# A change to a kernel

A Trainium2 kernel in raw Bass. Each change is traced through the code before it is run; then its result is given, and at the end why.

## The inputs

The reference program's inputs, by name, type and shape:

~~~text
L0_attn_inputs_embeds: float32 [8, 256, 128]
L0_attn_Wqkv: float32 [12, 384, 128]
L0_attn_bqkv: float32 [12, 384]
L0_attn_Wproj: float32 [12, 128, 128]
L0_attn_bproj: float32 [12, 128]
L0_ffn_q_w: float32 [128, 128]
L0_ffn_k_w: float32 [128, 128]
L0_ffn_v_w: float32 [128, 128]
L0_ffn_out_w: float32 [128, 128]
L0_ffn_gate_w: float32 [128, 128]
L0_ffn_gate_b: float32 [128]
L0_ffn_scale_w: float32 [16, 8]
L0_ffn_n1_g: float32 [128]
L0_ffn_n1_b: float32 [128]
L0_ffn_n2_g: float32 [128]
L0_ffn_n2_b: float32 [128]
L0_ffn_moe_gate_w: float32 [128, 8]
L0_ffn_moe_gate_b: float32 [8]
L0_ffn_w1: float32 [8, 128, 256]
L0_ffn_b1: float32 [8, 256]
L0_ffn_ln_g: float32 [8, 256]
L0_ffn_ln_b: float32 [8, 256]
L0_ffn_w2: float32 [8, 256, 128]
L0_ffn_b2: float32 [8, 128]
L0_ffn_res_scale: float32 [8]
~~~

## The kernel

This version passes the check below. Parts that the changes do not touch are left out, as marked.

~~~python
import numpy as np
import concourse.bass as bass
from concourse import mybir
from concourse.alu_op_type import AluOpType as ALU
from contextlib import ExitStack
fp32 = mybir.dt.float32
bf16 = mybir.dt.bfloat16
u32 = mybir.dt.uint32
ACT = mybir.ActivationFunctionType
AX = mybir.AxisListType
P = 128
B, T, C = 8, 256, 128
TT = T // P
NT = B * TT
# ... lines 15 to 17 left out
E, F = 8, 256
# ... lines 19 to 21 left out
QW = P // Q4
EPS = 1e-5
# ... lines 24 to 31 left out
def build(nc, x_d, lw_d, lb_d, fw, consts, out_d):
    ctx = ExitStack()
    with ctx:
        def sb(name, shape, dt=fp32):
            return ctx.enter_context(nc.sbuf_tensor(name, shape, dt))
        def sem(name):
            return ctx.enter_context(nc.semaphore(name))
        X = sb("X", [P, B, TT, C])
# ... lines 40 to 80 left out
        X2 = sb("X2", [P, NT, C])
# ... lines 82 to 90 left out
        ROWS = sb("ROWS", [P, 4, C])
        MG = sb("MG", [P, E])
        ER = sb("ER", [P, 3, E])
        NH = sb("NH", [P, NT])
        ST, MV, VE, RS = sb("ST", [P, NT, 6]), sb("MV", [P, NT, 2]), sb("VE", [P, NT]), sb("RS", [P, NT])
# ... lines 96 to 102 left out
        ACC = late_piece(NT * C).rearrange("p (n c) -> p n c", n=NT)
# ... lines 104 to 110 left out
        LNW = sb("LNW", [P, 2, FC, E])
        B1F = TH[0:3].rearrange("p n c -> p (n c)")
        TAKE = PT[0:3].rearrange("p a b c -> p (a b c)")
        B2F = X2[0:3, 0:E].rearrange("p n c -> p (n c)")
# ... lines 115 to 119 left out
        NB = sb("NB", [P, NT])
# ... lines 121 to 195 left out
        s_mv = sem("mean_variance_ready")
        s_ve = sem("variance_plus_eps_ready")
        s_rs = sem("rstd_ready")
# ... lines 199 to 215 left out
        s_mxd = sem("max_scores_done")
        s_max = sem("maxima_taken")
        s_mt = sem("maxima_transposed")
        s_sha = sem("shift_part_1")
        s_shb = sem("shift_rest_1")
        s_shc = sem("shift_part_2")
        s_shd = sem("shift_part_3")
        s_shs = [sem(f"shifts_stored_{u}") for u in range(2)]
        s_shl = [sem(f"shifts_loaded_{u}") for u in range(2)]
        s_qk = sem("scores_done")
        s_exp = sem("exponentials_ready")
        s_vs = sem("batch_values_ready")
        s_pv = sem("pv_done")
        s_ot = sem("outputs_copied")
        s_tr = sem("outputs_transposed")
        s_rc = sem("sums_inverted")
        s_on = sem("outputs_normalised")
        s_we = sem("expert_weights_loaded")
        s_eb = sem("expert_biases_loaded")
        s_zb = sem("expert_bias_steps")
        s_gbh = sem("half_gate_bias_ready")
        s_ott = sem("normalised_outputs_transposed")
        s_otc = sem("transposed_outputs_copied")
        s_gt = sem("gate_done")
        s_tg = sem("gate_tanh")
        s_og = sem("gated_outputs_ready")
# ... lines 242 to 247 stand in the diff
        s_lg = sem("logits_done")
        s_rch = sem("routing_steps")
        s_ed = sem("second_weight_exponential")
        s_oh = sem("routing_ready")
        s_zf = sem("sorted_rows_cleared")
        s_vsz = sem("values_cleared")
        s_sc = sem("slot_constants_loaded")
        s_pre = sem("tile_sums_doubled")
        s_rk = sem("ranks_done")
        s_slot = sem("slots_ready")
        s_te = sem("tile_experts_ready")
        s_sct = sem("x2_scattered")
        s_xs = [sem(f"sorted_x2_loaded_{u}") for u in range(2)]
        s_xst = sem("sorted_x2_transposed")
        s_xsc = sem("sorted_x2t_copied")
        s_h1 = sem("hidden_done")
        s_st2 = sem("hidden_statistics_taken")
        s_mv2 = sem("hidden_mean_variance")
        s_ve2 = sem("hidden_variance_plus_eps")
        s_rs2 = sem("hidden_rstd")
        s_nrm = sem("hidden_normalised")
        s_td = sem("hidden_transposed")
        s_gl = sem("gelu_ready")
        s_y = sem("expert_output_done")
        s_yc = sem("expert_output_copied")
        s_ys = [sem(f"sorted_outputs_stored_{u}") for u in range(2)]
        s_got = [sem(f"outputs_gathered_{u}") for u in range(4)]
        s_nb0 = sem("mean_times_rstd")
# ... lines 276 to 287 stand in the diff
                skip_runtime_bounds_check_because="it counts E - 2 comparisons")[1]
        def alone(engine, semaphore, value):
            engine.wait_ge(semaphore, value)
            engine.nop(nofuse=True)
        XN = X[:].rearrange("p b t c -> p (b t) c")
        cols = lambda i: slice(4 * P * i, 4 * P * (i + 1))
        flat = lambda ap: ap.rearrange("p a c -> p (a c)")
        XTF = XT[:].rearrange("p b t -> p (b t)")
        SROW = 3 * QW
        KEXP, KMAX = SROW + 3, 2 * QW + HD
        @block.sync
        def _(sp):
            sp.dma_start(AVG[:], consts["avg"]).then_inc(s_const, 16)
            for i in range(4):
                sp.dma_start(X[:, 2 * i:2 * i + 2], x_d[2 * i:2 * i + 2].rearrange("b (p t) c -> p b t c", t=TT)).then_inc(s_x[i // 2], 16)
            sp.dma_start(IDN[:], consts["ident"]).then_inc(s_const, 16)
            sp.dma_start(MASK[:], consts["mask"]).then_inc(s_const, 16)
            sp.dma_start(DIAG[:], consts["diag"]).then_inc(s_const, 16)
            sp.dma_start(B1F, fw["b1"].broadcast_to([3, E * F])).then_inc(s_eb, 16)
            sp.dma_start(ALF[:], consts["alf"]).then_inc(s_eb, 16)
            sp.dma_start(B2F, fw["b2"].broadcast_to([3, E * C])).then_inc(s_eb, 16)
            for u in range(2):
                sp.dma_start(WL[:, u, 0:WCOLS], lw_d[u]).then_inc(s_w[u], 16)
                sp.dma_start(BR[:, u, :], lb_d[u:u + 1, :].broadcast_to([B, 2 * C])).then_inc(s_w[u], 16)
            sp.wait_ge(s_vsz, 1)
            sp.dma_start(xs_d.rearrange("(p n) c -> p (n c)", p=P), VS[:].rearrange("p a b c d -> p (a b c d)")[:, 0:NS * C]).then_inc(s_zf, 16)
# ... lines 314 to 316 left out
            with sp.Fori(0, L // 2 - 1) as i:
                for u in range(2):
                    sp.wait_ge(s_mean, 2 * i + u + 2)
                    sp.dma_start(WL[:, u, 0:WCOLS], lw_d[bass.ds(2 * i + u + 2, 1)].rearrange("l p c -> p (l c)")).then_inc(s_w[u], 16)
                    sp.dma_start(BR[:, u, :], lb_d[bass.ds(2 * i + u + 2, 1), :].broadcast_to([B, 2 * C])).then_inc(s_w[u], 16)
# ... lines 322 to 326 left out
            sp.dma_start(ROWS[:], fw["rows"].broadcast_to([P, 4 * C]).rearrange("p (r c) -> p r c", r=4)).then_inc(s_we, 16)
            sp.dma_start(ER[:], fw["er"].broadcast_to([P, 3 * E]).rearrange("p (r c) -> p r c", r=3)).then_inc(s_we, 16)
# ... lines 329 to 332 left out
            def store_parts(half):
                sp.wait_ge(s_k3, (1, 4)[half])
                t = (slice(0, 2 * T), slice(2 * T, B * T))[half]
# ... lines 336 to 339 left out
            def load_queries(n, slot):
                q = scq[:, :, :, bass.ds(n * T, T)].rearrange("s h d t -> s d h t")
                row = 0
                for part, times in ((0, 3), (1, 2), (2, 1)):
                    for _ in range(times):
                        sp.dma_start(QS[HD * row:HD * (row + 1), slot], q[part]).then_inc(s_stk[slot], 16)
                        row += 1
            def load_keys(n, slot):
                k = sck[:, :, :, bass.ds(n * T, T)].rearrange("h s d t -> (s d) h t")
                row = 0
                for parts in (3, 2, 1):
                    sp.dma_start(KS[HD * row:HD * (row + parts), slot], k[0:HD * parts]).then_inc(s_stk[slot], 16)
                    row += parts
            def store_shift(n, slot, half):
                heads = slice(half * H // 2, (half + 1) * H // 2)
                sp.wait_ge(s_shd, 2 * n + half + 1)
                sp.dma_start(scm[slot, :, heads, :].rearrange("s h (q t) -> (h q) s t", q=TT), SH[:, half]).then_inc(s_shs[half], 16)
            def load_shift(n, slot, half):
                heads = slice(half * H // 2, (half + 1) * H // 2)
# ... lines 359 to 389 left out
            sp.dma_start(SLOT_CONSTS, consts["slots"].broadcast_to([P, E * NT + E * E + NX])).then_inc(s_sc, 16)
# ... lines 391 to 406 left out
            for i in range(4):
                sp.wait_ge(s_fo, i + 1)
                sp.dma_start(out_d[2 * i:2 * i + 2].rearrange("b (p t) c -> p b t c", t=TT),
                             ACC[:, 4 * i:4 * i + 4].rearrange("p (b t) c -> p b t c", t=TT)).then_inc(s_out, 16)
            sp.wait_ge(s_out, 64)
        @block.gpsimd
        def _(pool):
            nc.gpsimd.memset(VS[:], 0.0).then_inc(s_vsz, 1)
            nc.gpsimd.memset(KV[:], 0.0).then_inc(s_zero, 1)
            nc.gpsimd.memset(V8[:], 0.0).then_inc(s_zero, 1)
            pool.wait_ge(s_const, 64)
            nc.gpsimd.tensor_copy(RT[:], IDN[:].unsqueeze(1).broadcast_to([P, B, C])).then_inc(s_zero, 1)
            nc.gpsimd.tensor_copy(IA[:, 1], IDN[:].unsqueeze(1).broadcast_to([P, B, C])).then_inc(s_zero, 1)
            for a in (ONE3, B1P, B2P):
                nc.gpsimd.memset(a[:], 0.0).then_inc(s_zb, 1)
            pool.wait_ge(s_zb, 3)
            nc.gpsimd.memset(ONE3[0:3, :], 1.0).then_inc(s_zb, 1)
            pool.wait_ge(s_eb, 48)
            done = 4
            for full, parts in ((B1F, B1P), (B2F, B2P)):
                for r in range(3):
                    nc.gpsimd.tensor_copy(parts[0:3], full).then_inc(s_zb, 1)
                    done += 1
                    if r < 2:
                        pool.wait_ge(s_zb, done)
                        nc.gpsimd.tensor_scalar(TAKE[:, 0:full.shape[1]], parts[0:3], ALF[:, r:r + 1], None, ALU.mult).then_inc(s_zb, 1)
                        pool.wait_ge(s_zb, done + 1)
                        nc.gpsimd.tensor_tensor(full, full, TAKE[:, 0:full.shape[1]], ALU.add).then_inc(s_zb, 1)
                        pool.wait_ge(s_zb, done + 2)
                        done += 2
            nc.gpsimd.memset(NH[:], -0.5).then_inc(s_stk0, 1)
            nc.gpsimd.memset(VT[:, NT:], 0.0).then_inc(s_stk0, 1)
            nc.gpsimd.memset(STK[:].bitcast(u32), 0).then_inc(s_stk0, 1)
            pool.wait_ge(s_zf, 48)
            nc.gpsimd.memset(VS[:, :, :, :, HD:HD + 1], 1.0).then_inc(s_stk0, 1)
# ... lines 442 to 461 stand in the diff
                nc.gpsimd.tensor_tensor(k, k, KP[:, 0, c], ALU.subtract).then_inc(s_k1r, 1)
                pool.wait_ge(s_k2, i + 1)
                nc.gpsimd.tensor_tensor(KP[:, 2, c], k, KP[:, 1, c], ALU.subtract).then_inc(s_k3, 1)
            def batch_values(b, slot):
                nc.gpsimd.tensor_copy(VS[:, slot, :, :, 0:HD], VT[:, bass.ds(b * TT, TT)]).then_inc(s_vs, 1)
            def shift_parts(n, half, first=False):
                m = 2 * n + half
                pool.wait_ge(s_shb, m + 1)
                if not first:
                    alone(pool, s_shs[half], 16 * n)
                else:
                    pool.wait_ge(s_vs, NSLOT)
                nc.gpsimd.tensor_copy(SH[:, half, 1], SHF[:, half]).then_inc(s_shc, 1)
                pool.wait_ge(s_shc, m + 1)
                nc.gpsimd.tensor_tensor(SH[:, half, 2], SHF[:, half], SH[:, half, 1], ALU.subtract).then_inc(s_shd, 1)
            pool.wait_ge(s_vt, 4)
            for b in range(NSLOT):
                batch_values(b, b)
            for half in range(2):
                shift_parts(0, half, True)
            def pool_step(i, c):
                b = NSLOT * i + c
                if c > 0:
                    pool.wait_ge(s_pv, 8 * b)
                    alone(pool, s_shd, 2 * b + 2)
                    batch_values(b + 2, (c + 2) % NSLOT)
                    pool.wait_ge(s_vs, b + 3)
                for half in range(2):
                    shift_parts(b + 1, half)
            pool_step(0, 0)
# ... lines 492 to 504 stand in the diff
                nc.gpsimd.indirect_dma_start(xs_d, bass.IndirectOffsetOnAxis(SLOTI[:, n:n + 1], 0), X2[:, n, :], None).then_inc(s_sct, 16)
            def hidden_rstd(m, u):
                alone(pool, s_mv2, m + 1)
                nc.gpsimd.tensor_scalar(VE2[:, u], MV2[:, u, :, 1], EPS, None, ALU.add).then_inc(s_ve2, 1)
                alone(pool, s_ve2, m + 1)
                nc.gpsimd.tensor_tensor(RS2[:, u], VE2[:, u], NH[:, 0:2], ALU.pow).then_inc(s_rs2, 1)
            with pool.Fori(0, NPAIR // 2) as i:
                for u in range(2):
                    hidden_rstd(2 * i + u, u)
            hidden_rstd(NPAIR - 1, 0)
# ... lines 515 to 532 stand in the diff
            gather(1)
            late_rstd(0)
            gather(2)
            late_rstd(1)
            gather(3)
            for k in range(2, 8):
                late_rstd(k)
        @block.tensor
        def _(pe):
            mm = nc.tensor.matmul
            pe.wait_ge(s_const, 64)
            for g in range(2):
                pe.wait_ge(s_x[g], 32)
                for t in range(TT):
                    last = mm(batches(bank(g, 0)), AVG[:], X[:, GB * g:GB * (g + 1), t, :], start=t == 0, stop=t == TT - 1)
                last.then_inc(s_mrow, 1)
                for b in range(GB):
                    for t in range(TT):
                        last = mm(bank(g, 1)[:, b:b + 1], X[:, GB * g + b, t, :], AVG[:, 0:1], start=t == 0, stop=t == TT - 1)
                last.then_inc(s_mcol, 1)
            for g in range(2):
                pe.wait_ge(s_xc, 2 * g + 2)
                for b in range(GB):
                    xb = X[:, GB * g + b]
                    for t in range(TT):
                        last = mm(bank(g, 2)[:, b * C:(b + 1) * C], xb[:, t, :], xb[:, t, :], start=t == 0, stop=t == TT - 1)
# ... lines 559 to 574 left out
            def pe_layer(i, u, first=False, final=False):
# ... lines 576 to 588 left out
                for g in range(2):
                    pe.wait_ge(s_pc, 2 * l + g + 1)
                    pe.wait_ge(s_v8, 2 * l + g + 1)
                    for q in range(Q4):
                        quad = slice(QW * q, QW * (q + 1))
                        out = bank(g, 2)[quad, 0:GB * QW].rearrange("p (b j) -> p b j", b=GB)
                        mm(out, W[:, CKT + QW * q:CKT + QW * (q + 1)], GV[:, GB * g:GB * (g + 1), quad], start=True, stop=False)
                        last = mm(out, KV[:, quad], V8[:, GB * g:GB * (g + 1), quad], start=False, stop=True)
# ... lines 597 to 661 left out
            def turn_x1(i):
                pe.wait_ge(s_x1[i % 2], i // 2 + 1)
                for k in range(4):
                    last = nc.tensor.transpose(PS[:, i, k * P:(k + 1) * P], XN[:, 4 * i + k, :], IDN[:])
# ... lines 666 to 748 left out
            def x2_turned(i):
                pe.wait_ge(s_x2, i + 1)
                for k in range(4):
                    last = nc.tensor.transpose(PS[:, i, k * P:(k + 1) * P], X2[:, 4 * i + k, :], IDN[:])
# ... lines 753 to 758 left out
            def pe_step(i, c, first=False, last=False, beside={}):
                b, r = NSLOT * i + c, c % NSLOT
                for j in range(8):
# ... lines 762 to 776 left out
                    elif not first:
# ... lines 778 to 878 left out
        @block.scalar
        def _(act):
# ... lines 881 to 890 left out
                    act.wait_ge(s_p, 2 * l + g + 1)
                    copy(GV[:, GB * g:GB * (g + 1), :], batches(bank(g, 0))).then_inc(s_pc, 1)
                for g in range(0 if first else 2):
                    act.wait_ge(s_r, 2 * l + g - 1)
                    copy(RT[:, GB * g:GB * (g + 1), :], batches(bank(g, 3))).then_inc(s_rt, 1)
                for g in range(2):
                    act.wait_ge(s_b, 2 * l + g + 1)
                    copy(BT[:, GB * g:GB * (g + 1), :].rearrange("p (k b) c -> p k (b c)", k=2),
                         PS[:, 4 * g:4 * g + 2, 0:2 * BQ]).then_inc(s_bt, 1)
                for g in range(0 if final else 2):
                    act.wait_ge(s_u, 2 * l + g + 1)
                    copy(U[:, GB * g:GB * (g + 1), :], batches(bank(g, 3))).then_inc(s_uc, 1)
            act_layer(0, 0, first=True)
            act_layer(0, 1)
            with act.Fori(0, L // 2 - 2) as i:
                for u in range(2):
                    act_layer(i + 1, u)
            act_layer(L // 2 - 1, 0)
            act_layer(L // 2 - 1, 1, final=True)
            act.wait_ge(s_ms, 1)
            for i in (1, 3):
                act.wait_ge(s_h, i + 1)
                for b in (2 * i, 2 * i + 1):
                    o = nc.scalar.activation(flat(HT)[:, b * T:(b + 1) * T], PS[:, i, (b % 2) * T:(b % 2 + 1) * T],
                                             ACT.Identity, bias=MSUM[:, b:b + 1])
                o.then_inc(s_hta, 1)
# ... lines 917 to 923 stand in the diff
                                             scale=RS[:, n:n + 1], bias=NB[:, n:n + 1])
                o.then_inc(s_x1[1], 1)
                act.wait_ge(s_x1t, i + 1)
                copy(XTF[:, cols(i)], PS[:, i, :]).then_inc(s_xtc, 1)
            def keys_scaled(i):
                act.wait_ge(s_kd, i + 1)
                nc.scalar.activation(flat(KF)[:, cols(i)], PS[:, i, :], ACT.Copy, scale=SCALE).then_inc(s_kf, 1)
                act.wait_ge(s_kf, i + 1)
                copy(KP[:, 0, cols(i)], flat(KF)[:, cols(i)]).then_inc(s_k1, 1)
            def tanh_scale(i):
                act.wait_ge(s_z, i + 1)
                nc.scalar.activation(flat(TH[:])[:, cols(i)], PS[:, 4 + i, :], ACT.Tanh, scale=0.5).then_inc(s_th, 1)
            def key_part_2(i):
                act.wait_ge(s_k1r, i + 1)
                copy(KP[:, 1, cols(i)], flat(KF)[:, cols(i)]).then_inc(s_k2, 1)
            def query_part_1(i):
                act.wait_ge(s_qs, i + 1)
                copy(QP[:, 0, cols(i)], flat(QF)[:, cols(i)]).then_inc(s_q1, 1)
            def query_part_2(i):
                act.wait_ge(s_q1r, i + 1)
                copy(QP[:, 1, cols(i)], flat(QF)[:, cols(i)]).then_inc(s_q2, 1)
            keys_scaled(0)
            tanh_scale(0)
            key_part_2(0)
            query_part_1(0)
            keys_scaled(1)
            query_part_2(0)
            tanh_scale(1)
            keys_scaled(2)
            for i in range(1, 4):
                key_part_2(i)
                query_part_1(i)
                if i < 3:
                    tanh_scale(i + 1)
                query_part_2(i)
                if i == 1:
                    keys_scaled(3)
            def copy_out(b, g, slot):
                act.wait_ge(s_pv, 8 * b + 2 * g + 2)
                copy(OTS[:, slot, g, :], PS[:, 6, 0:T]).then_inc(s_ot, 1)
            def gate_tanh(i):
                if i == 0:
# ... lines 966 to 971 stand in the diff
            def act_step(i, c, first=False, beside={}):
                b, r = NSLOT * i + c, c % NSLOT
                for j in range(8):
                    for k in (0, 1):
                        act.wait_ge(s_qk, 16 * b + 2 * j + k + 1)
                        if not (first and j < 2):
                            act.wait_ge(s_pv, 8 * b + j - 1)
                        nc.scalar.activation(PT[:, (2 * j + k) % 4], PS[:, 4 + k, :].rearrange("p (h t) -> p h t", h=2),
                                             ACT.Exp).then_inc(s_exp, 1)
                    if j % 2 == 0 and j > 0:
                        copy_out(b, j // 2 - 1, r)
                    elif j == 0 and not first:
                        copy_out(b - 1, 3, (c - 1) % NSLOT)
                    for work, n in beside.get(j, ()):
                        work(n)
            act_step(0, 0, first=True)
            with act.Fori(0, 2) as i:
                for u in range(3):
# ... lines 990 to 997 stand in the diff
            nc.scalar.activation(R1[5][:], R1[4][:], ACT.Exp).then_inc(s_ed, 1)
            def gelu(m, u, x):
                alone(act, s_td, m + 1)
                for k in range(2):
                    for c in range(FC):
                        o = nc.scalar.activation(GT[:, u, c, k * P:(k + 1) * P], PS[:, 2 + u, (2 * c + k) * P:(2 * c + k + 1) * P], ACT.Gelu,
                                                 scale=LNW[:, 0, c, bass.ds(x[k], 1)], bias=LNW[:, 1, c, bass.ds(x[k], 1)])
                o.then_inc(s_gl, 1)
            def copy_output(h, u, m):
                act.wait_ge(s_ys[u], 16 * h + 16)
                act.wait_ge(s_y, m + 1)
                copy(YS[:, u].rearrange("p k c -> p (k c)"), PS[:, 6 + u, 0:2 * C]).then_inc(s_yc, 1)
            for u in range(2):
                nc.scalar.copy(RC[:, u, 0:1], IDN[:, 0:1]).then_inc(s_ys[u], 16)
            nc.scalar.activation(RC[:, 1, 1:2], IDN[:, 0:1], ACT.Gelu)
            act.wait_ge(s_te, 1)
            gelu(0, 0, tile_experts(mybir.EngineType.Activation, 0, 2))
            with act.Fori(0, NPAIR // 2) as i:
                x = tile_experts(mybir.EngineType.Activation, 4 * i, 8)
                for u in range(2):
                    m = 2 * i + 1 + u
# ... lines 1019 to 1029 stand in the diff
            for g in range(2):
                dve.wait_ge(s_mrow, g + 1)
                for t in range(TT):
                    xg = X[:, GB * g:GB * (g + 1), t, :]
                    if t == 0:
                        dve.wait_ge(s_mcol, g + 1)
                    tt(xg, xg, batches(bank(g, 0)), ALU.subtract).then_inc(s_xc, 1)
            for M, done in ((MEAN0, s_zero), (MEAN, s_mean)):
                for g in range(2):
                    o = nc.vector.tensor_copy(M[:, GB * g:GB * (g + 1)], bank(g, 1)[:, 0:GB])
                o.then_inc(done, 1)
            for g in range(2):
                dve.wait_ge(s_gram, g + 1)
                nc.vector.tensor_copy(G[:, GB * g:GB * (g + 1), :], batches(bank(g, 2))).then_inc(s_g, 1)
            dve.wait_ge(s_zero, 5)
            def dve_layer(i, u, first=False, final=False):
                l = 2 * i + u
                dve.wait_ge(s_row, l + 1)
                tt(KV[0:B, :], bank(0, 3)[0:B, 0:2 * C], BR[:, u, :], ALU.add).then_inc(s_kv, 1)
                dve.wait_ge(s_qbd, l + 1)
                nc.vector.tensor_scalar(WL[:, u, CQB:CQB + B], bank(1, 3)[:, 0:B], WL[:, u, CBQ:CBQ + 1], None, ALU.add).then_inc(s_qb, 1)
                dve.wait_ge(s_kv, l + 1)
                for g in range(2):
                    tt(V8[0:B, GB * g:GB * (g + 1)], KV[0:B, C:].unsqueeze(1).broadcast_to([B, GB, C]),
                       DIAG[:, GB * g:GB * (g + 1)].unsqueeze(2).broadcast_to([B, GB, C]), ALU.mult).then_inc(s_v8, 1)
                for g in range(2):
                    dve.wait_ge(s_k, 2 * l + g + 1)
                    tt(MF[:, GB * g:GB * (g + 1), :].rearrange("p b (q j) -> p b q j", q=Q4),
                       bank(g, 2)[:, 0:GB * QW].rearrange("p (b j) -> p b j", b=GB).unsqueeze(2).broadcast_to([P, GB, Q4, QW]),
                       MASK[:].unsqueeze(1).broadcast_to([P, GB, Q4, QW]), ALU.mult).then_inc(s_m, 1)
                for g in range(2):
                    dve.wait_ge(s_a, 2 * l + g + 1)
                    tt(IA[:, u, GB * g:GB * (g + 1), :], batches(bank(g, 2)),
                       IDN[:].unsqueeze(1).broadcast_to([P, GB, C]), ALU.add).then_inc(s_ia, 1)
                for g in range(2):
                    dve.wait_ge(s_ym, 2 * l + g + 1)
                    m = MEAN[:, GB * g:GB * (g + 1)]
                    o = nc.vector.scalar_tensor_tensor(m, bank(g, 0)[:, 0:GB], WL[:, u, CBP:CBP + 1], m, ALU.add, ALU.add)
# ... lines 1068 to 1078 left out
            for g in range(2):
                dve.wait_ge(s_r, 2 * (L - 1) + g + 1)
                tt(IR[:, GB * g:GB * (g + 1), :], batches(bank(g, 3)),
                   IDN[:].unsqueeze(1).broadcast_to([P, GB, C]), ALU.add).then_inc(s_ir, 1)
            dve.wait_ge(s_mean, L + 1)
            tt(MSUM[:], MEAN[:], MEAN0[:], ALU.add).then_inc(s_ms, 1)
            dve.wait_ge(s_ms, 1)
            def residual_copied(i):
                dve.wait_ge(s_h, i + 1)
                for b in (2 * i, 2 * i + 1):
                    o = nc.vector.tensor_scalar(flat(HT)[:, b * T:(b + 1) * T], PS[:, i, (b % 2) * T:(b % 2 + 1) * T],
                                                MSUM[:, b:b + 1], None, ALU.add)
# ... lines 1091 to 1093 left out
            nc.vector.tensor_scalar(SWB[:], EM[:], SWC[:, 0:1], None, ALU.mult).then_inc(s_swb, 1)
            def statistics(src, i, k0):
# ... lines 1096 to 1099 left out
                for k in range(4):
                    o = nc.vector.bn_aggr(MV[:, 4 * i + k, :], ST[:, 4 * i + k, :])
                o.then_inc(s_mv, 1)
            for i in range(4):
# ... lines 1104 to 1107 left out
                if i in (1, 3):
                    j = i - 1
                    dve.wait_ge(s_rs, j + 1)
                    for k in range(4):
                        n = 4 * j + k
                        o = nc.vector.tensor_scalar(XN[:, n, :], PS[:, 4 + j, k * P:(k + 1) * P], MV[:, n, 0:1], RS[:, n:n + 1],
                                                    ALU.subtract, ALU.mult)
# ... lines 1115 to 1118 left out
            def queries_scaled(i):
                q = flat(QF)[:, cols(i)]
                dve.wait_ge(s_th, i + 1)
                nc.vector.scalar_tensor_tensor(q, flat(TH[:])[:, cols(i)], 1.0, q, ALU.add, ALU.mult).then_inc(s_qs, 1)
            def query_rest_1(i):
                q = flat(QF)[:, cols(i)]
                dve.wait_ge(s_q1, i + 1)
                tt(q, q, QP[:, 0, cols(i)], ALU.subtract).then_inc(s_q1r, 1)
            def query_part_3(i):
                dve.wait_ge(s_q2, i + 1)
                tt(QP[:, 2, cols(i)], flat(QF)[:, cols(i)], QP[:, 1, cols(i)], ALU.subtract).then_inc(s_q3, 1)
# ... lines 1130 to 1153 left out
            def shift_part(n, half, first=False):
# ... lines 1155 to 1160 left out
                tt(SHF[:, half], PS[0:H, 7, 0:P], SH[:, half, 0], ALU.subtract).then_inc(s_shb, 1)
            def normalise(b, qt):
                dve.wait_ge(s_tr, 2 * b + qt + 1)
                o = PS[:, 7, :].rearrange("p (h d) -> p h d", d=QW)
                nc.vector.reciprocal(RC[:, qt, :], o[:, :, HD]).then_inc(s_rc, 1)
                dve.wait_ge(s_rc, 2 * b + qt + 1)
                tt(ON[:, bass.ds(2 * b + qt, 1), :].rearrange("p o (h d) -> p (o h) d", d=HD), o[:, :, 0:HD],
                   RC[:, qt, :].unsqueeze(2).broadcast_to([P, H, HD]), ALU.mult).then_inc(s_on, 1)
            for j in range(8):
                take_max(j, j, 0)
                if j == 4:
                    shift_part(0, 0, True)
            shift_part(0, 1, True)
            for j in range(2):
                take_max(8 + j, j, 1)
            quad = lambda ap, i: ap[:, 4 * i:4 * i + 4, :]
            stt = nc.vector.scalar_tensor_tensor
            def outputs_copied(i):
                dve.wait_ge(s_ott, i + 1)
                nc.vector.tensor_copy(flat(OT)[:, cols(i)], PS[:, i, :]).then_inc(s_otc, 1)
            def outputs_gated(i):
                dve.wait_ge(s_tg, i + 1)
                o = flat(OT)[:, cols(i)]
                stt(o, flat(TH[:])[:, cols(i)], 1.0, o, ALU.add, ALU.mult).then_inc(s_og, 1)
            def residual(i):
                dve.wait_ge(s_at, i + 1)
# ... lines 1187 to 1193 stand in the diff
                o.then_inc(s_xn, 1)
                dve.wait_ge(s_xn, i + 1)
                dve.wait_ge(s_rs, 4 + i + 1)
                for n in range(4 * i, 4 * i + 4):
                    o = stt(X2[:, n, :], X2[:, n, :], RS[:, n:n + 1], ROWS[:, 1, :], ALU.mult, ALU.add)
                o.then_inc(s_x2, 1)
            def dve_step(i, c, first=False, last=False, beside={}):
                b = NSLOT * i + c
                for j in range(8):
                    if not last:
                        take_max(8 * b + j + 10, (j + 2) % 8, (c + (1 if j < 6 else 2)) % NSLOT)
                    if j == 2 and not last:
                        shift_part(b + 1, 0)
                    if j == 3 and not first:
                        normalise(b - 1, 0)
                    if j == 5 and not first:
                        normalise(b - 1, 1)
                    if j == 6 and not last:
                        shift_part(b + 1, 1)
                    for work, n in beside.get(j, ()):
                        work(n)
            dve_step(0, 0, first=True)
            with dve.Fori(0, 2) as i:
                for u in range(3):
                    dve_step(i, 1 + u)
            dve.wait_ge(s_we, 16 * 7)
            nc.vector.tensor_scalar(GBH[:, 1:2], GBH[:, 0:1], 0.5, None, ALU.mult).then_inc(s_gbh, 1)
            dve_step(0, 7, last=True, beside={0: [(outputs_copied, 0)], 1: [(outputs_copied, 1)], 2: [(outputs_copied, 2)],
                                              5: [(outputs_gated, 0)], 6: [(outputs_gated, 1)],
                                              7: [(outputs_gated, 2), (residual, 0)]})
            normalise(7, 0)
            residual(1)
            normalise(7, 1)
            outputs_copied(3)
            x2_norm(0)
            residual(2)
            x2_norm(1)
# ... lines 1231 to 1237 stand in the diff
                chain[0] += 1
                ins.then_inc(s_rch, 1)
                dve.wait_ge(s_rch, chain[0])
            per = lambda a: a[:].unsqueeze(2).broadcast_to([P, NT, E])
            each = lambda r: ER[:, r, :].unsqueeze(1).broadcast_to([P, NT, E])
            lg, t8, l2 = (a[:] for a in RT8)
            top1, key1, top2, key2, diff, expd = R1
            red = lambda out, in_, op=ALU.max: nc.vector.tensor_reduce(out[:], in_, AX.X, op)
            for zeros in (SUMS[0][:, 0:NT // 2], SUMS[1][:, 0:NT // 2], OH[:, NT:]):
                nc.vector.memset(zeros, 0.0)
            dve.wait_ge(s_lg, 4)
            link(tt(lg, PS[:, 5, 0:NT * E].rearrange("p (n e) -> p n e", n=NT), each(0), ALU.add))
            link(red(top1, lg))
            link(tt(t8, lg, per(top1), ALU.is_equal))
            link(tt(t8, t8, each(2), ALU.mult))
            link(red(key1, t8))
            link(tt(t8, each(2), per(key1), ALU.is_equal))
            link(nc.vector.scalar_tensor_tensor(l2, t8, -3.0e38, lg, ALU.mult, ALU.add))
            link(red(top2, l2))
            link(tt(t8, l2, per(top2), ALU.is_equal))
            link(tt(t8, t8, each(2), ALU.mult))
            link(red(key2, t8))
            link(tt(key1[:], key1[:], key2[:], ALU.min))
            tt(OH[:, 0:NT], each(2), per(key1), ALU.is_equal).then_inc(s_oh, 1)
            link(tt(SUMS[1][:, NT // 2:], each(2), per(key1), ALU.is_equal))
            for r in range(4):
                a, b, back = SUMS[1 - r % 2], SUMS[r % 2], 1 << r
                tt(b[:, NT // 2:], a[:, NT // 2:], a[:, NT // 2 - back:NT // 2 + NT - back], ALU.add).then_inc(s_pre, 1)
                if r < 3:
                    dve.wait_ge(s_pre, r + 1)
            link(tt(diff[:], top2[:], top1[:], ALU.subtract))
            rank = PS[:, 1, 0:(NT + 1) * E].rearrange("p (n e) -> p n e", e=E)
            dve.wait_ge(s_rk, 1)
            link(tt(FULL, rank[:, NT, :].unsqueeze(2).broadcast_to([P, E, NT]), TILES, ALU.is_gt))
            link(red(NTILE, FULL, ALU.add))
            link(tt(BEFORE, LOWER, NTILE[:].unsqueeze(1).broadcast_to([P, E, E]), ALU.mult))
            link(red(START, BEFORE, ALU.add))
            link(stt(BASE, START[:].unsqueeze(1).broadcast_to([P, NT, E]), float(P), rank[:, 0:NT, :], ALU.mult, ALU.add))
            link(tt(BASE, BASE, OH[:, 0:NT], ALU.mult))
            link(red(SLOT, BASE, ALU.add))
            nc.vector.tensor_copy(SLOTI[:], SLOT[:]).then_inc(s_slot, 1)
            link(tt(LATER, TILE.unsqueeze(2).broadcast_to([P, NX, E - 2]), START[:, 2:E].unsqueeze(1).broadcast_to([P, NX, E - 2]), ALU.is_ge))
            link(red(TEXP, LATER, ALU.add))
            nc.vector.tensor_copy(TEXPI[:], TEXP[:]).then_inc(s_te, 1)
            link(tt(t8, OH[:, 0:NT], each(1), ALU.mult))
            link(red(RSC, t8, ALU.add))
            dve.wait_ge(s_ed, 1)
            link(nc.vector.tensor_scalar(key1[:], expd[:], 1.0, None, ALU.add))
            link(nc.vector.reciprocal(key2[:], key1[:]))
            link(tt(top1[:], expd[:], key2[:], ALU.mult))
            link(tt(WS[:], top1[:], key2[:], ALU.add))
            link(tt(SW[:], RSC[:], WS[:], ALU.mult))
            link(nc.vector.tensor_scalar(diff[:], WS[:], 1.0, None, ALU.add))
            for n in range(NT):
                o = nc.vector.tensor_scalar(TH[:, n, :], X2[:, n, :], diff[:, n:n + 1], None, ALU.mult)
# ... lines 1293 to 1307 left out
            def hidden_normalise(m, u):
                dve.wait_ge(s_rs2, m + 1)
                for k in range(2):
                    o = nc.vector.tensor_scalar(HN[:, u, k, :], PS[:, u, k * F:(k + 1) * F], MV2[:, u, k, 0:1], RS2[:, u, k:k + 1],
                                                ALU.subtract, ALU.mult)
                o.then_inc(s_nrm, 1)
            copy_x(0, 0)
            copy_x(1, 1)
            hidden_statistics(0, 0)
            copy_x(2, 0)
            hidden_normalise(0, 0)
            with dve.Fori(0, NPAIR // 2 - 1) as i:
                for u in range(2):
                    m = 2 * i + u
                    hidden_statistics(m + 1, 1 - u)
                    copy_x(m + 3, 1 - u)
                    hidden_normalise(m + 1, 1 - u)
            for m in (NPAIR - 2, NPAIR - 1):
                hidden_statistics(m, m % 2)
                hidden_normalise(m, m % 2)
            dve.wait_ge(s_xb, 1)
            dve.wait_ge(s_wx, 1)
            for k, (part, i) in enumerate(FINAL):
                four = range(4 * i, 4 * i + 4)
                if part == "expert":
                    dve.wait_ge(s_got[i], 64)
                    for n in four:
                        o = stt(ACC[:, n, :], ACC[:, n, :], SW[:, n:n + 1], TH[:, n, :], ALU.mult, ALU.add)
# ... lines 1336 to 1351 stand in the diff
    mask = np.zeros((P, Q4, QW), np.float32)
    for i in range(P):
        q = i // QW
        a = (i % QW) // HD * HD
        mask[i, q, a:a + HD] = SCALE
    return {"avg": np.full((P, P), 1.0 / T, np.float32), "ident": np.eye(P, dtype=np.float32), "mask": mask,
            "diag": (np.eye(B) * T).astype(np.float32),
            "alf": np.array([[0, 0], [-1, 0], [-1, -1]], np.float32),
            "unit": np.concatenate([np.triu(np.ones((P, P)), 1), np.ones((P, P))], axis=1).astype(np.float32),
            "slots": np.concatenate([np.tile(P * np.arange(NT), E), np.tril(np.ones((E, E)), -1).reshape(-1), np.arange(NX)])[None].astype(np.float32),
            "em": np.kron(np.eye(H), np.ones((HD, HD))).astype(np.float32)}
def layer_pack(Wqkv, bqkv, Wproj, bproj):
    t = lambda a: np.swapaxes(a, 1, 2)
    Wq, Wk, Wv = Wqkv[:, :C], Wqkv[:, C:2 * C], Wqkv[:, 2 * C:]
    lw = np.ascontiguousarray(np.concatenate([bqkv[:, :C, None], bproj[:, :, None], t(Wk), t(Wv), t(Wq), t(Wproj), Wq], axis=2))
    return lw, np.ascontiguousarray(bqkv[:, C:])
def kernel(**inputs):
    import concourse.bacc as bacc
    from concourse.bass_utils import run_bass_kernel_spmd
    a = {k.replace("L0_", ""): np.asarray(v) for k, v in inputs.items()}
    lw, lb = layer_pack(a["attn_Wqkv"], a["attn_bqkv"], a["attn_Wproj"], a["attn_bproj"])
    order = list(range(1, E)) + [0]
    col = lambda v: np.ascontiguousarray(v.reshape(-1, 1))
    by_unit = lambda v: v[order].reshape(E, FC, P).transpose(2, 1, 0)
    index = np.arange(E, 0, -1).astype(np.float32)
    arrays = {
# ... lines 1378 to 1381 left out
        "er": np.concatenate([a["ffn_moe_gate_b"], a["ffn_res_scale"], index])[None],
# ... lines 1383 to 1394 left out
~~~

## The check

Each version is built for the chip and then run in the instruction-level simulator with its race detector on. The run must end, and the outputs must be finite and agree with the reference within bounds. A version can fail by a data race, a semaphore race, a deadlock, NaN or inf, wrong values, a read of memory that it has not written, or a refusal by the build. The simulator fills memory that was never written with NaN and refuses most reads of bytes that still belong to an earlier tile.

## Change 1, to the kernel above

~~~diff
--- before.py
+++ after.py
@@ -242,6 +242,7 @@
         s_at = sem("out_projection_done")
         s_xp = sem("attention_residual_ready")
         s_xn = sem("x2_normalised")
+        s_x2n = sem("x2_normalised_by_act")
         s_x2 = sem("x2_ready")
         s_x2t = sem("x2_transposed")
         s_x2c = sem("x2t_copied")
@@ -276,12 +277,14 @@
         s_nb = sem("shift_ready")
         s_wx = sem("weighted_x2_ready")
         s_xb = sem("x1_plus_bias_ready")
-        s_f1, s_f2, s_f3 = (sem(f"final_{n}") for n in ("weighted", "centred", "summed"))
+        s_f1, s_f2, s_f3, s_f4 = (sem(f"final_{n}") for n in ("weighted", "normalised", "summed", "gained"))
         s_fo = sem("output_rows_ready")
         block = ctx.enter_context(nc.Block())
         NPAIR = NS // 2
         assert NS % 2 == 0 and NPAIR % 2 == 1
         FINAL = [("expert", 0), ("expert", 1), ("block", 0), ("expert", 2), ("block", 1), ("expert", 3), ("block", 2), ("block", 3)]
+        SHIFTS = [("x1", 1), ("x1", 3), ("x2", 0), ("x2", 1), ("x2", 2)] + [p for p in FINAL if p != ("expert", 3)]
+        shift_count = lambda part, i: SHIFTS.index((part, i)) + 1
         def tile_experts(engine, first, n):
             return nc.values_load_multi_w_load_instructions(
                 TEXPI[0:1, bass.ds(first, n)], engines=(engine,), min_val=0, max_val=E - 2,
@@ -442,20 +445,19 @@
             pool.wait_ge(s_stk0, 4)
             nc.gpsimd.memset(KS[SROW:SROW + 3], 1.0).then_inc(s_stk0, 1)
             pool.wait_ge(s_stk0, 5)
-            def rstd(i):
+            def rstd(norm, part, i):
                 t = slice(4 * i, 4 * i + 4)
-                pool.wait_ge(s_mv, i + 1)
+                pool.wait_ge(s_mv, norm + 1)
                 nc.gpsimd.tensor_scalar(VE[:, t], MV[:, t, 1], EPS, None, ALU.add).then_inc(s_ve, 1)
-                pool.wait_ge(s_ve, i + 1)
+                pool.wait_ge(s_ve, norm + 1)
                 nc.gpsimd.tensor_tensor(RS[:, t], VE[:, t], NH[:, t], ALU.pow).then_inc(s_rs, 1)
+                if (part, i) in SHIFTS:
+                    pool.wait_ge(s_rs, norm + 1)
+                    nc.gpsimd.tensor_tensor(VE[:, t], MV[:, t, 0], RS[:, t], ALU.mult).then_inc(s_nb0, 1)
+                    pool.wait_ge(s_nb0, shift_count(part, i))
+                    nc.gpsimd.tensor_scalar(NB[:, t], VE[:, t], -1.0, None, ALU.mult).then_inc(s_nb, 1)
             for i in range(4):
-                rstd(i)
-                if i % 2:
-                    t = slice(4 * i, 4 * i + 4)
-                    pool.wait_ge(s_rs, i + 1)
-                    nc.gpsimd.tensor_tensor(VE[:, t], MV[:, t, 0], RS[:, t], ALU.mult).then_inc(s_nb0, 1)
-                    pool.wait_ge(s_nb0, i // 2 + 1)
-                    nc.gpsimd.tensor_scalar(NB[:, t], VE[:, t], -1.0, None, ALU.mult).then_inc(s_nb, 1)
+                rstd(i, "x1", i)
             for i in range(4):
                 k, c = flat(KF)[:, cols(i)], cols(i)
                 pool.wait_ge(s_k1, i + 1)
@@ -492,13 +494,9 @@
             with pool.Fori(0, 2) as i:
                 for u in range(3):
                     pool_step(i, 1 + u)
+            pool.wait_ge(s_shd, 16)
             for i in range(4):
-                pool.wait_ge(s_shd, 16)
-                t = slice(4 * i, 4 * i + 4)
-                pool.wait_ge(s_mv, i + 5)
-                nc.gpsimd.tensor_scalar(VE[:, t], MV[:, t, 1], EPS, None, ALU.add).then_inc(s_ve, 1)
-                pool.wait_ge(s_ve, i + 5)
-                nc.gpsimd.tensor_tensor(RS[:, t], VE[:, t], NH[:, t], ALU.pow).then_inc(s_rs, 1)
+                rstd(4 + i, "x2", i)
             nc.gpsimd.tensor_tensor(XN, XN, ROWS[:, 3, :].unsqueeze(1).broadcast_to([P, NT, C]), ALU.add).then_inc(s_xb, 1)
             pool.wait_ge(s_slot, 1)
             for n in range(NT):
@@ -515,18 +513,7 @@
             def gather(i):
                 for n in range(4 * i, 4 * i + 4):
                     nc.gpsimd.indirect_dma_start(ACC[:, n, :], None, ys_d, bass.IndirectOffsetOnAxis(SLOTI[:, n:n + 1], 0)).then_inc(s_got[i], 16)
-            def late_rstd(k):
-                part, i = FINAL[k]
-                t = slice(4 * i, 4 * i + 4)
-                pool.wait_ge(s_mv, 8 + k + 1)
-                nc.gpsimd.tensor_scalar(VE[:, t], MV[:, t, 1], EPS, None, ALU.add).then_inc(s_ve, 1)
-                pool.wait_ge(s_ve, 8 + k + 1)
-                nc.gpsimd.tensor_tensor(RS[:, t], VE[:, t], NH[:, t], ALU.pow).then_inc(s_rs, 1)
-                if part == "block":
-                    pool.wait_ge(s_rs, 8 + k + 1)
-                    nc.gpsimd.tensor_tensor(VE[:, t], MV[:, t, 0], RS[:, t], ALU.mult).then_inc(s_nb0, 1)
-                    pool.wait_ge(s_nb0, 2 + i + 1)
-                    nc.gpsimd.tensor_scalar(NB[:, t], VE[:, t], -1.0, None, ALU.mult).then_inc(s_nb, 1)
+            late_rstd = lambda k: rstd(8 + k, *FINAL[k])
             for u in range(2):
                 pool.wait_ge(s_ys[u], 16 + 16 * ((NPAIR + 1 - u) // 2))
             gather(0)
@@ -917,7 +904,7 @@
             for i in (1, 3):
                 act.wait_ge(s_x1t, i)
                 copy(XTF[:, cols(i - 1)], PS[:, i - 1, :]).then_inc(s_xtc, 1)
-                act.wait_ge(s_nb, i // 2 + 1)
+                act.wait_ge(s_nb, shift_count("x1", i))
                 for k in range(4):
                     n = 4 * i + k
                     o = nc.scalar.activation(XN[:, n, :], PS[:, 4 + i, k * P:(k + 1) * P], ACT.Identity,
@@ -966,6 +953,11 @@
                     act.wait_ge(s_gbh, 1)
                 act.wait_ge(s_gt, i + 1)
                 nc.scalar.activation(flat(TH[:])[:, cols(i)], PS[:, i, :], ACT.Tanh, scale=0.5, bias=GBH[:, 1:2]).then_inc(s_tg, 1)
+            def x2_normalised(i):
+                act.wait_ge(s_nb, shift_count("x2", i))
+                for n in range(4 * i, 4 * i + 4):
+                    o = nc.scalar.activation(X2[:, n, :], X2[:, n, :], ACT.Identity, scale=RS[:, n:n + 1], bias=NB[:, n:n + 1])
+                o.then_inc(s_x2n, 1)
             def x2t_copied(i):
                 act.wait_ge(s_x2t, i + 1)
                 copy(X2T[:, cols(i)], PS[:, i, :]).then_inc(s_x2c, 1)
@@ -990,8 +982,11 @@
                     act_step(i, 1 + u)
             act_step(0, 7, beside={3: [(gate_tanh, 0)], 4: [(gate_tanh, 1)], 5: [(gate_tanh, 2)]})
             copy_out(7, 3, 7 % NSLOT)
+            x2_normalised(0)
+            x2_normalised(1)
             x2t_copied(0)
             gate_tanh(3)
+            x2_normalised(2)
             for i in range(1, 4):
                 x2t_copied(i)
             act.wait_ge(s_rch, 14)
@@ -1019,11 +1014,12 @@
                     gelu(m, 1 - u, x[2 + 2 * u:4 + 2 * u])
                     copy_output(i, u, m - 1)
             copy_output(NPAIR // 2, 0, NPAIR - 1)
-            for i in range(4):
-                act.wait_ge(s_nb, 2 + i + 1)
-                for n in range(4 * i, 4 * i + 4):
-                    o = nc.scalar.activation(ACC[:, n, :], ACC[:, n, :], ACT.Identity, scale=RS[:, n:n + 1], bias=NB[:, n:n + 1])
-                o.then_inc(s_fo, 1)
+            for part, i in FINAL:
+                if (part, i) in SHIFTS:
+                    act.wait_ge(s_nb, shift_count(part, i))
+                    for n in range(4 * i, 4 * i + 4):
+                        o = nc.scalar.activation(ACC[:, n, :], ACC[:, n, :], ACT.Identity, scale=RS[:, n:n + 1], bias=NB[:, n:n + 1])
+                    o.then_inc(s_fo if part == "block" else s_f2, 1)
         @block.vector
         def _(dve):
             tt = nc.vector.tensor_tensor
@@ -1187,7 +1183,13 @@
                 stt(quad(X2, i), PS[:, i, :].rearrange("p (k c) -> p k c", k=4), 0.5, quad(XN, i), ALU.mult, ALU.add).then_inc(s_xp, 1)
                 dve.wait_ge(s_xp, i + 1)
                 statistics(lambda k: X2[:, 4 * i + k, :], i, 4)
+            row = lambda r: ROWS[:, r, :].unsqueeze(1).broadcast_to([P, 4, C])
             def x2_norm(i):
+                dve.wait_ge(s_x2n, i + 1)
+                tt(quad(X2, i), quad(X2, i), row(0), ALU.mult).then_inc(s_xn, 1)
+                dve.wait_ge(s_xn, i + 1)
+                tt(quad(X2, i), quad(X2, i), row(1), ALU.add).then_inc(s_x2, 1)
+            def x2_norm_last(i):
                 dve.wait_ge(s_mv, 4 + i + 1)
                 for n in range(4 * i, 4 * i + 4):
                     o = stt(X2[:, n, :], X2[:, n, :], MV[:, n, 0:1], ROWS[:, 0, :], ALU.subtract, ALU.mult)
@@ -1231,7 +1233,7 @@
             outputs_gated(3)
             x2_norm(2)
             residual(3)
-            x2_norm(3)
+            x2_norm_last(3)
             dve.wait_ge(s_vs, NSLOT + 6)
             chain = [0]
             def link(ins):
@@ -1336,16 +1338,23 @@
                     o.then_inc(s_f1, 1)
                     dve.wait_ge(s_f1, i + 1)
                     statistics(lambda t: ACC[:, 4 * i + t, :], i, 8 + k - i)
-                    dve.wait_ge(s_mv, 8 + k + 1)
-                    for n in four:
-                        o = stt(ACC[:, n, :], ACC[:, n, :], MV[:, n, 0:1], ROWS[:, 2, :], ALU.subtract, ALU.mult)
-                    o.then_inc(s_f2, 1)
+                    if i == 3:
+                        dve.wait_ge(s_mv, 8 + k + 1)
+                        for n in four:
+                            o = stt(ACC[:, n, :], ACC[:, n, :], MV[:, n, 0:1], ROWS[:, 2, :], ALU.subtract, ALU.mult)
+                        o.then_inc(s_f2, 1)
+                elif i < 3:
+                    dve.wait_ge(s_f2, i + 1)
+                    tt(quad(ACC, i), quad(ACC, i), row(2), ALU.mult).then_inc(s_f4, 1)
+                    dve.wait_ge(s_f4, i + 1)
+                    tt(quad(ACC, i), quad(ACC, i), quad(XN, i), ALU.add).then_inc(s_f3, 1)
                 else:
-                    dve.wait_ge(s_f2, i + 1)
+                    dve.wait_ge(s_f2, 4)
                     dve.wait_ge(s_rs, 8 + FINAL.index(("expert", i)) + 1)
                     for n in four:
                         o = stt(ACC[:, n, :], ACC[:, n, :], RS[:, n:n + 1], XN[:, n, :], ALU.mult, ALU.add)
                     o.then_inc(s_f3, 1)
+                if part == "block":
                     dve.wait_ge(s_f3, i + 1)
                     statistics(lambda t: ACC[:, 4 * i + t, :], i, 8 + k - i)
 def host_consts():
~~~

### Trace

1. Hunks in order.
 - 242: new semaphore `s_x2n`.
 - 276: `s_f4` added. `SHIFTS` and `shift_count` are added.
 - 442: `rstd(norm, part, i)` merges three bodies. It touches VE, RS, NB, MV and s_ve, s_rs, s_nb0, s_nb.
 - 492: the x2 loop calls `rstd(4 + i, "x2", i)`. `s_shd` is waited once, before the loop.
 - 515: `late_rstd` becomes a lambda over `rstd`.
 - 917: the x1 wait on `s_nb` uses `shift_count`.
 - 966 and 990: scalar engine `x2_normalised(0..2)`, in place on X2, increments s_x2n.
 - 1019: the scalar engine walks FINAL, in place on ACC, and increments s_f2 for experts, s_fo for blocks.
 - 1187 and 1231: `x2_norm` becomes two tensor_tensors. `x2_norm_last(3)` is the old form.
 - 1336: expert 3 keeps the vector centring and its s_f2 increment. Blocks 0..2 use s_f4. Block 3 waits s_f2 at 4.

2. `SHIFTS` by count: x1-1=1, x1-3=2, x2-0=3, x2-1=4, x2-2=5, expert0=6, expert1=7, block0=8, expert2=9, block1=10, block2=11, block3=12. The pool runs norms 0..3, then 4..7, then 8..15 in FINAL order, so it reaches these entries in exactly this order. Each pass does one `s_nb0` and one `s_nb` increment. The x1 waits become 1 and 2, as before (1//2+1=1, 3//2+1=2).

3. Does `s_mv` agree with `norm + 1`? x2 statistics use k0=4, giving i+5 against 4+i+1. The final ones use 8+k, giving 9+k. They agree. Part of `statistics` is left out; its increment `o.then_inc(s_mv, 1)` is printed.

4. Are VE, NB, RS and MV reused too early? Within `rstd`, VE is rewritten after `pool.wait_ge(s_rs, norm + 1)`, so the pow has read it. NB reads it after the `s_nb0` wait. Expert i later rewrites VE, RS and NB of the same columns after an s_mv wait. That follows vector work after `dve.wait_ge(s_x2n, i + 1)`, which follows the scalar engine's reads and s_nb. MV is overwritten by the expert statistics after the same chain. For blocks the chain is s_nb, scalar pass, s_f2, vector passes, statistics, s_mv, provided the s_f2 wait really stands for expert i. That proviso is tested in step 8.

5. x2 path, first trip: residual(0) writes X2[0:4], waits s_xp, takes statistics, s_mv=5. The pool gives s_nb=3, the scalar engine normalises in place and s_x2n=1. The vector engine then multiplies by `row(0)`, waits s_xn 1 and adds `row(1)`, s_x2=1. Trip 2 is alike with s_nb=5, s_x2n=3. Last: `x2_norm_last(3)` waits s_mv 8, increments s_xn to 4, waits 4, then s_rs at 8. ROWS is loaded before, by `dve.wait_ge(s_we, 16 * 7)`. Shapes are [P,4,C] throughout, all in SBUF, which is legal for both engines.

6. Can the new scalar order block? `x2_normalised(0)` needs residual(0), placed in vector step 7 at j=7. `x2_normalised(1)` needs residual(1), after normalise(7,0), whose PE transposes need `copy_out(7, 3, ...)`, issued earlier. residual(1) needs gated output 1, from tanh 1, also earlier. `x2_normalised(2)` comes after `gate_tanh(3)`. It needs residual(2), which follows `x2_norm(0)` on the vector queue, and that needs s_x2n=1, already produced. `outputs_gated(3)` needs tanh 3, issued before `x2_normalised(2)`. No cycle shows in the printed lines. The PE's own order is left out.

7. The final section, vector queue: k=0 expert0, k=1 expert1, k=2 block0 (waits s_f2 1), k=3 expert2, k=4 block1 (waits 2), k=5 expert3, k=6 block2 (waits 3), k=7 block3 (waits 4). Scalar queue: expert0, expert1, block0, expert2, block1, block2, block3, with s_f2 at expert0, expert1 and expert2. s_f4 reaches 1, 2, 3 at blocks 0..2, and s_f3 reaches 1..4. Those two have one incrementing engine each.

8. s_f2 has two incrementing engines: the scalar line `o.then_inc(s_fo if part == "block" else s_f2, 1)` three times, and the vector line under `if i == 3:` once, at k=5. Which increments can meet a wait? At k=2 and k=4 the vector increment has not been issued, so values 1 and 2 can only be expert0 and expert1. At k=6 the vector engine has already issued expert3's increment. Value 3 can then be expert0 + expert1 + expert3, with expert2 missing, or all three scalar increments.

9. Is expert2's scalar pass ordered before k=6 by something else? It needs s_nb 9, from pool `late_rstd(3)`. That comes after `gather(3)` and `late_rstd(2)`. The vector engine at k=5 waits `s_got[3]` at 64, which needs only gather(3), then s_f1 4 and s_mv 14, both its own. k=4 waits s_f2 2, s_f4 2 and s_f3 2, which say nothing of expert2. No printed line makes k=5 or k=6 follow the scalar pass of expert2. That pass also sits behind block0 on the scalar queue, and the pool must run late_rstd(2) first, so a late arrival is plausible.

10. Consequence: `dve.wait_ge(s_f2, i + 1)` with i=2 can pass while the scalar engine still rewrites ACC[:, 8:12]. The multiply by `row(2)` would then run beside it. The architecture overview in the Trainium skill says the engines run in parallel and synchronize only through semaphores, so nothing else closes this. A count of 3 does not name its increments.

11. Block 3's wait of 4 needs all four increments, so it is sound. Its `s_rs` wait is 8+5+1=14, expert3's value. Scalar block passes wait s_nb 8, 10, 11, 12, matching step 2. The output DMAs wait s_fo 1..4, incremented in order by one engine.

12. Weighing: the s_f2 wait of 3 is ambiguous by its structure, since the expert2 and expert3 increments are unordered. The overlapping access of ACC[8:12] is the result only on schedules where expert2 is late. The semaphore race therefore ranks ahead of the data race and wrong values. Everything else traced is ordered. The forecast is a failure by a semaphore race on s_f2 in the final section.

Verdict before the run: it fails with a semaphore race (chance of passing: 4 in 100).

### Result

The version failed with a semaphore race.

~~~text
SemaphoreRace: DVE (I-5078) waits for semaphore $245 final_normalised >= 3, which can be met by Activation (I-4102) (incremented it to 3) and also by DVE (I-5076) (incremented it to 4): on hardware the wait may pass after either.
~~~

## Trying a fix

Step 8 found this: at block 2's wait for `s_f2` 3, Activation's increment to 3 is expert 2's and DVE's to 4 is expert 3's. The DVE increment can leave `s_f2`. DVE-only `s_f1` can take it as its fifth, which block 3 awaits, without another semaphore.

~~~diff
--- before.py
+++ after.py
@@ -1343,5 +1343,5 @@
                         for n in four:
                             o = stt(ACC[:, n, :], ACC[:, n, :], MV[:, n, 0:1], ROWS[:, 2, :], ALU.subtract, ALU.mult)
-                        o.then_inc(s_f2, 1)
+                        o.then_inc(s_f1, 1)
                 elif i < 3:
                     dve.wait_ge(s_f2, i + 1)
@@ -1350,5 +1350,5 @@
                     tt(quad(ACC, i), quad(ACC, i), quad(XN, i), ALU.add).then_inc(s_f3, 1)
                 else:
-                    dve.wait_ge(s_f2, 4)
+                    dve.wait_ge(s_f1, 5)
                     dve.wait_ge(s_rs, 8 + FINAL.index(("expert", i)) + 1)
                     for n in four:
~~~

`s_f2` then has only the scalar engine's three ordered increments, so 3 means expert 2. `s_f1` reaches 4 through the weighted passes; its fifth increment follows the wait for 4 and names expert 3's centring, so block 3's wait for 5 is exact. Block 3 touches only ACC[12:16], which the scalar engine has not yet rewritten. The remaining risk is a second fault hidden behind the first, likely in left-out lines; it weighs little. Chance of passing: 90 in 100.

The patched version passed the check.

The run confirms that the message is gone, that `s_f1` at 5 serves block 3, and that no second fault stood behind the first; the patched version was not run on a chip. The patch cures the fault: a count of 3 on `s_f2` now means the three expert passes of the scalar engine. It adds no order beyond the one that this wait was meant to give, after expert 2's scalar pass, and gives up no part of the change. The name "weighted" now also covers expert 3's centring.

## Why change 1 failed

The rule that decides is the message's: a wait must not be reachable by an increment that is unordered against those it is meant to count. An increment outside the count is safe when it is ordered after the wait or after the counted increments; expert 3's was neither. In the starting kernel DVE made all the `s_f2` increments, in expert order.

A chip would be harmed on an unlucky schedule (not run): DVE could multiply ACC[:, 8:12] by `row(2)` while Activation is still normalising it in place.

The trace in hindsight. Steps 8 and 9 decided it, and both hold. The result settles the ambiguity of the wait for 3. The overlap on ACC[:, 8:12] in step 10 shares this cause and was not itself reported; the patched version does not have it.

Step 4 is false for i=3. "That follows vector work after `dve.wait_ge(s_x2n, i + 1)`" does not hold there, since `x2_norm_last` waits on `s_mv`, `s_xn` and `s_rs`, and `s_x2n` gets only three increments. "Expert i later rewrites VE, RS and NB" also fails there: ("expert", 3) is not in `SHIFTS`, so NB is not written. For block 3 the stated chain "s_nb, scalar pass, s_f2" fails as well, since expert 3 has no scalar pass and DVE made its `s_f2` increment.

Step 5's "Shapes are [P,4,C] throughout, all in SBUF" holds only for the new `tt` lines of `x2_norm`: the scalar pass and `x2_norm_last` work on rows `X2[:, n, :]`, and `residual` reads `PS`.

Step 6 rested on the left-out tensor-engine lines; step 3 partly on the left-out body of `statistics`.

To carry over. When a change moves some of a semaphore's increments to another engine, list for each wait every increment that may already have been issued, and check that only the intended ones can make up its value.
